# A change to a kernel

A Trainium2 kernel in raw Bass. Each change is traced through the code before it is run; then its result is given, and at the end why.

## The inputs

From the reference program:

~~~python
kernel_name = 'mk_hybrid_d2_jaxref_r8_2f08df'
~~~

The reference program's inputs, by name, type and shape:

~~~text
L0_attn_a_hidden_states: float32 [1, 1024, 256]
L0_attn_a_Wq: float32 [256, 256]
L0_attn_a_bq: float32 [256]
L0_attn_a_Wk: float32 [256, 256]
L0_attn_a_bk: float32 [256]
L0_attn_a_Wv: float32 [256, 256]
L0_attn_a_bv: float32 [256]
L0_attn_a_Wo: float32 [256, 256]
L0_attn_a_bo: float32 [256]
L0_attn_a_truth_gate: float32 [1]
L0_attn_a_balance_gate: float32 [1]
L0_attn_a_order_gate: float32 [1]
L0_attn_a_justice_gate: float32 [1]
L0_attn_a_harmony_gate: float32 [1]
L0_attn_b_Wq: float32 [256, 192]
L0_attn_b_Wk: float32 [256, 192]
L0_attn_b_Wv: float32 [256, 384]
L0_attn_b_Wa: float32 [256, 6]
L0_attn_b_Wb: float32 [256, 6]
L0_attn_b_Wg: float32 [256, 384]
L0_attn_b_Wo: float32 [384, 256]
L0_attn_b_conv_wq: float32 [192, 4]
L0_attn_b_conv_wk: float32 [192, 4]
L0_attn_b_conv_wv: float32 [384, 4]
L0_attn_b_A_log: float32 [6]
L0_attn_b_dt_bias: float32 [6]
L0_attn_b_norm_weight: float32 [64]
L0_ffn_W_up: float32 [1024, 256]
L0_ffn_W_gate: float32 [1024, 256]
L0_ffn_W_down: float32 [256, 1024]
L1_attn_a_key: float32 [2, 256, 256]
L1_attn_a_value: float32 [2, 256, 256]
L1_attn_a_Wqkv: float32 [768, 256]
L1_attn_a_Wproj: float32 [256, 256]
L1_attn_a_bproj: float32 [256]
L1_attn_b_Wqd: float32 [256, 64]
L1_attn_b_Wqu: float32 [64, 256]
L1_attn_b_Wqr: float32 [64, 1024]
L1_attn_b_Wkvd: float32 [256, 64]
L1_attn_b_Wku: float32 [64, 256]
L1_attn_b_Wvu: float32 [64, 256]
L1_attn_b_Wkr: float32 [256, 64]
L1_attn_b_Wo: float32 [256, 256]
L1_ffn_gate_w: float32 [8, 256]
L1_ffn_w_up: float32 [704, 256]
L1_ffn_w_gate: float32 [704, 256]
L1_ffn_w_down: float32 [256, 704]
L1_ffn_up_A: float32 [8, 16, 256]
L1_ffn_up_B: float32 [8, 704, 16]
L1_ffn_gate_A: float32 [8, 16, 256]
L1_ffn_gate_B: float32 [8, 704, 16]
L1_ffn_down_A: float32 [8, 16, 704]
L1_ffn_down_B: float32 [8, 256, 16]
~~~

## The kernel

This version passes the check below. Parts that the changes do not touch are left out, as marked.

~~~python
from contextlib import ExitStack
import numpy as np
import concourse.bass as bass
from concourse import mybir
F32 = mybir.dt.float32
BF16 = mybir.dt.bfloat16
U32 = mybir.dt.uint32
ALU = mybir.AluOpType
ACT = mybir.ActivationFunctionType
AX = mybir.AxisListType
P = 128
S = 1024
D = 256
NT = S // P
KT = D // P
HALF = 512
NH2 = S // HALF
HEADS = 16
HD = D // HEADS
# ... lines 20 to 25 left out
        self.XNT = self.sb("xn_features", [P, KT, S], F32)
        self.ident = self.sb("identity", [P, P], F32)
# ... lines 28 to 37 left out
        self.psum = self.ps("psum", [P, 8, HALF], F32)
# ... lines 39 to 43 left out
    def sem(self, name):
        self.n += 1
        self.sems.append(self.nc.alloc_semaphore(f"{name}_{self.n}"))
        return self.sems[-1]
# ... lines 48 to 55 left out
class Norm:
    PAIRS, BEHIND = NT // 2, 3
    def __init__(self, core, tag, scope):
        self.core, sem = core, lambda n: core.sem(f"{tag}_next_{n}")
# ... lines 60 to 62 left out
        self.xn_even, self.xn_odd, self.turned, self.taken = (
            sem(n) for n in ("xn_even", "xn_odd", "transposed", "taken"))
# ... lines 65 to 85 left out
    def act(self, act):
# ... lines 87 to 91 left out
        for p in range(self.PAIRS):
            act.wait_ge(self.mv_done, 2 * p + 2)
            act.activation(core.std[:, 2 * p:2 * p + 2], core.mv[:, 2 * p:2 * p + 2, 1], ACT.Sqrt,
                           bias=core.eps[:, 0:1]).then_inc(self.std_done, 1)
            act.wait_ge(self.shift_done, p + 1)
            act.activation(self.xn[:, 2 * p, :], core.X[:, 2 * p, :], ACT.Identity, bias=core.shift[:, 2 * p:2 * p + 1],
                           scale=core.rstd[:, 2 * p:2 * p + 1]).then_inc(self.xn_even, 1)
# ... lines 99 to 116 left out
def load_inputs(nc, core, x_dram, loads):
    X, ident = core.X, core.ident
    zeroed, made = core.sem("ident_zeroed"), core.sem("consts_made")
    x_loaded = [core.sem(f"x_loaded_{p}") for p in range(Norm.PAIRS)]
    with ExitStack() as tmp:
        norm = Norm(core, "in", tmp)
        with nc.Block() as block:
# ... lines 124 to 144 left out
            def _(pool):
# ... lines 146 to 150 left out
                pool.affine_select(out=ident[:], in_=ident[:], compare_op=ALU.not_equal, fill=1.0, base=0,
                                   pattern=[[-1, P]], channel_multiplier=1).then_inc(made, 1)
# ... lines 153 to 164 left out
def ternary_weights(nc, core, scope, w, loaded):
    scale = core.sb("ternary_scales", [P, 3], F32, scope)
# ... lines 167 to 172 left out
    absum, total, scaled, halves, low = (core.sem("ternary_" + n) for n in
# ... lines 174 to 205 left out
def ternary_ffn(nc, core, tag, weights, loads):
    scale, ups, gates, downs = weights
    X, XNT, psum = core.X, core.XNT, core.psum
    sem = lambda n: core.sem(tag + n)
# ... lines 210 to 212 left out
    with ExitStack() as tmp:
# ... lines 214 to 222 left out
        with nc.Block() as block:
# ... lines 224 to 252 left out
            def _(act):
# ... lines 254 to 259 left out
                for u in range(len(units) + 2):
                    if u < len(units):
# ... lines 262 to 264 left out
                        act.activation(sil[:, u % 2, :], psum[:, 2 * (u % 2), :], ACT.Silu,
                                       scale=scale[:, 0:1]).then_inc(act_done, 1)
# ... lines 267 to 317 left out
def attention_heads(nc, core, tag, causal, V, O, q_max, k_max, keys, queries, shift_row, exp_kw,
                    shift_dt, mask=None, head_loads=None, prep=None, rope=None):
    psum, ident = core.psum, core.ident
    sem = lambda n: core.sem(f"{tag}_{n}")
    PB = 4
# ... lines 323 to 348 left out
    with ExitStack() as tmp:
# ... lines 350 to 356 left out
        if causal:
            masked_scores = sb("masked_scores", [P, RING, P])
            masked = sem("probs_masked")
# ... lines 360 to 363 left out
        with nc.Block() as block:
            if prep:
                @block.gpsimd
                def _(pool):
                    prep.pool(pool)
                    if causal:
                        for n in range(CHUNKS):
                            c = n % NT
                            pool.wait_ge(e_done, n + 1)
                            own = pr[:, n % PB, c * P:(c + 1) * P]
                            pool.affine_select(out=own, in_=own, compare_op=ALU.is_ge, fill=0.0, base=0,
                                               pattern=[[1, P]], channel_multiplier=-1).then_inc(masked, 1)
# ... lines 376 to 380 left out
            def _(pe):
# ... lines 382 to 397 left out
                def turn(h):
                    n = turn_place(h)
                    o = psum[:, RB + n % RING, :]
                    pe.wait_ge(ring_out, n - RING + 1)
                    if h < HEADS:
                        pe.wait_ge(m_done, h + 1)
                        last = pe.transpose(o[0:NT, 2 * P:3 * P], nm[:, h % 2, :], ident[:])
                    if h >= 2:
                        pe.wait_ge(o_kept, h - 1)
                        for b in range(2):
                            last = pe.transpose(o[:, b * P:(b + 1) * P], oT[:, h % 2, b * P:(b + 1) * P], ident[:])
                    last.then_inc(ring_in, 1)
# ... lines 410 to 470 left out
            def _(dve):
                def row_max(m):
                    h, qt = m // NT, m % NT
                    for i, (a, b) in enumerate(pieces(qt)):
                        n = place(m, i)
                        o = psum[:, RB + n % RING, :]
                        own = causal and i == count[qt] - 1
# ... lines 478 to 491 left out
                def turned(h):
# ... lines 493 to 545 left out
            def _(act):
# ... lines 547 to 561 left out
                for n in range(CHUNKS):
# ... lines 563 to 570 left out
                    act.activation(pr[:, n % PB, q_from(c):],
                                   psum[:, 2 * (n % 2):2 * (n % 2) + 2, :].rearrange("p a n -> p (a n)")[:, q_from(c):],
                                   ACT.Exp, **exp_kw).then_inc(e_done, 1)
# ... lines 574 to 588 left out
def attention16(nc, core, tag, early, wv_d, wo_d, biases, gates, pos_d, next_loads):
    X, XNT, psum, ident = core.X, core.XNT, core.psum, core.ident
    sem = lambda n: core.sem(f"{tag}_{n}")
    wq, wk, first_loaded, _ = early
    with ExitStack() as tmp:
# ... lines 594 to 596 left out
        with ExitStack() as tmp2:
            sb2 = lambda n, shape, dt=F32: core.sb(n, shape, dt, tmp2)
# ... lines 599 to 619 left out
            def loads(sp):
# ... lines 621 to 629 left out
                sp.dma_start(bo[:], biases["bo"].rearrange("(a n) -> a n", a=1).broadcast_to([P, D])).then_inc(loaded, 16)
            class Prep:
# ... lines 632 to 666 left out
                def act(act):
                    def keep_full(n, half):
# ... lines 669 to 673 left out
                        scale = HD ** -0.5 if gates is None else esc[:]
                        act.activation(full[:, n % 2, half * HALF:(half + 1) * HALF],
                                       psum[:, 2 * (n % 2) + half, :], ACT.Identity,
                                       bias=bqk[:, which, f:f + 1] if gates is not None else 0.0,
                                       scale=1.0 if which else scale).then_inc(full_done, 1)
# ... lines 679 to 684 left out
                    def keep_v(t):
                        act.wait_ge(v_ready, 2 * (t // 2) + 2)
                        act.activation(V[:, t, :, 0:HD], psum[:, 4 + t // 2, (t % 2) * D:(t % 2 + 1) * D].rearrange(
                            "p (h d) -> p h d", d=HD), ACT.Copy,
                            scale=1.0 if gates is None else ebias[:, t:t + 1]).then_inc(v_done, 1)
                    if gates is not None:
# ... lines 691 to 693 left out
                        act.activation(ebias[:], ebias[:], ACT.Exp).then_inc(factor_done, 1)
# ... lines 695 to 710 left out
                def split(eng, n):
# ... lines 712 to 715 left out
                    eng.tensor_tensor(rest[:, n % 2, :], full[:, n % 2, :], parts[:, ORDER[n], 0, :],
                                      ALU.subtract).then_inc(r1, 1)
                @staticmethod
                def split_low(eng, n):
                    eng.wait_ge(mid, n + 1)
                    eng.tensor_tensor(parts[:, ORDER[n], 2, :], rest[:, n % 2, :], parts[:, ORDER[n], 1, :],
                                      ALU.subtract).then_inc(lo, 1)
                @staticmethod
                def dve(dve):
                    if gates is not None:
                        dve.wait_ge(gates_in, 1)
                        dve.tensor_scalar(ebias[:], pos[:], g3[:, 1:2], 0.05, ALU.mult, ALU.mult).then_inc(factor_in, 1)
                        dve.tensor_scalar(esc[:], g3[:, 0:1], -0.1 / HD ** 0.5, 1.0 / HD ** 0.5,
                                          ALU.mult, ALU.add).then_inc(scale_done, 1)
# ... lines 730 to 736 left out
                def pool(pool):
# ... lines 738 to 740 left out
                    else:
                        pool.wait_ge(factor_done, 1)
                        pool.tensor_copy(V[:, :, :, HD], ebias[:].unsqueeze(2).broadcast_to([P, NT, HEADS])).then_inc(pads, 1)
# ... lines 744 to 750 left out
                    for t in range(NT):
                        pool.tensor_tensor(X[:, t, :], X[:, t, :], bo[:], ALU.add).then_inc(bias_in, 1)
# ... lines 753 to 798 left out
def project_out(nc, core, tag, O, wo, next_loads, tiles=KT, OT=None):
    X, psum, ident = core.X, core.psum, core.ident
    turned, kept, ready, added = (core.sem(f"{tag}_{n}") for n in ("o_turned", "o_features", "proj", "added"))
    with ExitStack() as tmp:
        OT = core.sb("attended_features", [P, tiles, S], F32, tmp) if OT is None else OT
        norm = Norm(core, tag, tmp)
        with nc.Block() as block:
# ... lines 806 to 810 left out
            def _(pe):
                for n in range(NH2 * tiles):
                    half, f = n // tiles, n % tiles
                    if n >= 4:
                        pe.wait_ge(kept, n - 3)
                    for i in range(4):
                        t = 4 * half + i
                        last = pe.transpose(psum[:, n % 4, i * P:(i + 1) * P], O[:, t, f * P:(f + 1) * P], ident[:])
                    last.then_inc(turned, 1)
                for t in range(NT):
                    pe.wait_ge(kept, tiles * (t // 4 + 1))
# ... lines 822 to 829 left out
            def _(act):
                for n in range(NH2 * tiles):
                    half, f = n // tiles, n % tiles
                    act.wait_ge(turned, n + 1)
                    act.activation(OT[:, f, half * HALF:(half + 1) * HALF], psum[:, n % 4, :],
                                   ACT.Copy).then_inc(kept, 1)
                norm.act(act)
            @block.vector
            def _(dve):
                for t in range(NT):
                    dve.wait_ge(ready, t + 1)
                    dve.tensor_tensor(X[:, t, :], psum[:, 4 + t % 4, 0:D], X[:, t, :], ALU.add).then_inc(added, 1)
                    dve.wait_ge(added, t + 1)
                    norm.dve(dve, t)
GH, GK, GV = 6, 32, 64
QKW, VWD = GH * GK, GH * GV
FW = 2 * QKW + VWD
NF = FW // P
TAPS = 4
T32 = 32
GROUP_HEADS = (4, 2)
NG = len(GROUP_HEADS)
GCH = tuple(h * (S // P) for h in GROUP_HEADS)
# ... lines 853 to 859 stand in the diff
def gated_delta_early(core, tag, d):
    a = KT * FW
    wqkv = core.arena[:, 0:a].rearrange("p (k n) -> p k n", k=KT)
    wgab = core.arena[:, a:a + KT * GW].rearrange("p (k n) -> p k n", k=KT)
    cw = core.arena[:, EA_ARENA:EA_ARENA + NF * TAPS].rearrange("p (f t) -> p f t", t=TAPS)
    loaded = core.next_sem(tag + "_w_loaded")
    def loads(sp):
        for k in range(KT):
            sp.dma_start(wqkv[:, k, :], d["wqkv"][k * P:(k + 1) * P, :]).then_inc(loaded, 16)
            sp.dma_start(wgab[:, k, :], d["wgab"][k * P:(k + 1) * P, :]).then_inc(loaded, 16)
# ... lines 870 to 875 stand in the diff
        sb = lambda n, shape, dt=F32: core.sb(n, shape, dt, tmp)
        SG = sb("silu_gate", [P, NT, VWD])
        KBE = sb("k_beta_eg", [P, NT, GH, GK])
        YT = sb("conv_tokens", [P, NT, FW])
        by_head = lambda a, c: a.rearrange("p t (h c) -> p t h c", c=c)
        QE, KD, BV = (by_head(YT[:, :, 0:QKW], GK), by_head(YT[:, :, QKW:2 * QKW], GK), by_head(YT[:, :, 2 * QKW:], GV))
        ETH = sb("exp_total_by_row", [P, 2, NT])
        G = sb("g_sums", [P, NT, GH])
        g = sb("g", [P, NT, GH])
        wo = sb("delta_wo", [P, 3, D])
        nw = sb("norm_weight", [P, GV])
        tri = sb("upper_ones", [P, P])
        QET = sb("qe_features", [P, 2, S])
        wload = sem("wo_loaded")
        with ExitStack() as mid_scope:
            sbm = lambda n, shape, dt=F32: core.sb(n, shape, dt, mid_scope)
            PT = sbm("p_by_key", [P, GH * NT, P])
            EA = core.arena[:, 0:EA_ARENA].rearrange("p (c n) -> p c n", n=P)
# ... lines 894 to 906 left out
            def substitute(eng, n):
                step, blocks = swept[n], 4 * GCH[n]
                eng.wait_ge(t_eye, 16 * NG)
                eng.wait_ge(a_loaded[n], 16)
                for i in range(T32 - 1):
# ... lines 912 to 915 left out
                    eng.tensor_tensor(prod, MA[n][:, i, i + 1:].unsqueeze(2).broadcast_to([blocks, rows, cols]),
                                      TB[n][:, i, 0:cols].unsqueeze(1).broadcast_to([blocks, rows, cols]),
                                      ALU.mult).then_inc(step, 1)
                    eng.wait_ge(step, 2 * i + 1)
                    eng.tensor_tensor(TB[n][:, i + 1:, 0:cols], TB[n][:, i + 1:, 0:cols], prod,
                                      ALU.add).then_inc(step, 1)
                eng.wait_ge(step, 2 * (T32 - 1))
                eng.tensor_copy(MA[n][:], TB[n][:].rearrange("p t j -> p j t")).then_inc(step, 1)
            def load_a_blocks(sp, n):
                for q in range(4):
                    sp.dma_start(a_scratch[n][q].rearrange("c j t -> j c t"), EA[group(q), chunks_of(n), group(q)]
# ... lines 927 to 930 left out
            def store_t_blocks(sp, n):
                sp.wait_ge(swept[n], 2 * T32 - 1)
                for i, o in enumerate((MA, TB)):
                    sp.dma_start(t_scratch[n][i].rearrange("q c j t -> (q c) (j t)"),
                                 o[n][:].rearrange("p j t -> p (j t)")).then_inc(t_written[n], 16)
            norm_scope = ExitStack()
            sbn = lambda n, shape, dt=F32: core.sb(n, shape, dt, norm_scope)
# ... lines 938 to 944 stand in the diff
            g_spread = [sem(f"g_rows_of_head_{h}") for h in range(GH)]
            with ExitStack() as tmp2:
                sb2 = lambda n, shape, dt=F32: core.sb(n, shape, dt, tmp2)
                AB = sb2("ab", [P, NT, 2 * GH])
                dtb, alog = sb2("dt_bias", [P, GH]), sb2("a_log", [P, GH])
                head_loads = sem("dt_alog_loaded")
                with ExitStack() as tmp3:
                    sb3 = lambda n, shape, dt=F32: core.sb(n, shape, dt, tmp3)
                    wqkv, wgab, cw, loaded, _ = early
                    Y = PT[:].rearrange("p (f a) n -> p f (a n)", f=NF)
                    proj, tapped, conv = sem("proj"), sem("tap"), sem("conv")
                    silu, turned, kept = sem("silu"), sem("turned"), sem("kept")
                    gate_in, gate_out, ab_out = sem("gate_in"), sem("gate_out"), sem("ab_out")
                    tri_made = sem("tri")
                    def loads(sp):
                        sp.dma_start(wo[:], d["wo"].rearrange("(k p) n -> p k n", p=P)).then_inc(wload, 16)
                        sp.dma_start(nw[:], d["nw"].rearrange("(a n) -> a n", a=1).broadcast_to([P, GV])
                                     ).then_inc(wload, 16)
                        sp.dma_start(dtb[:], d["dt"].rearrange("(a n) -> a n", a=1).broadcast_to([P, GH])
                                     ).then_inc(head_loads, 16)
                        sp.dma_start(alog[:], d["alog"].rearrange("(a n) -> a n", a=1).broadcast_to([P, GH])
                                     ).then_inc(head_loads, 16)
                    with nc.Block() as block:
# ... lines 968 to 973 left out
                        def _(pool):
                            pool.affine_select(out=tri[:], in_=core.ones_sq[:], compare_op=ALU.is_ge, fill=0.0,
                                               base=0, pattern=[[1, P]], channel_multiplier=-1).then_inc(tri_made, 1)
                        @block.tensor
                        def _(pe):
                            pe.wait_ge(loaded, 16 * 5)
                            def project(f):
                                if f >= 2:
                                    pe.wait_ge(conv, TAPS - 1 + (TAPS - 1) * (f - 2))
                                for half in range(NH2):
                                    for k in range(KT):
                                        last = pe.matmul(psum[:, 2 * (f % 2) + half, :],
                                                         wqkv[:, k, f * P:(f + 1) * P],
                                                         XNT[:, k, half * HALF:(half + 1) * HALF],
                                                         start=(k == 0), stop=(k == KT - 1))
                                last.then_inc(proj, 1)
                            def turn(f):
                                pe.wait_ge(silu, f + 1)
                                for half in range(NH2):
                                    n = 2 * f + half
                                    if n >= 2:
                                        pe.wait_ge(kept, n - 1)
                                    for i in range(4):
                                        t = 4 * half + i
                                        last = pe.transpose(psum[:, 4 + n % 2, i * P:(i + 1) * P],
                                                            Y[:, f, t * P:(t + 1) * P], ident[:])
                                    last.then_inc(turned, 1)
# ... lines 1001 to 1017 left out
                        def _(act):
# ... lines 1019 to 1022 left out
                            for f in range(NF + 1):
                                if f < NF:
                                    act.wait_ge(proj, f + 1)
                                    act.activation(Y[:, f, :], psum[:, 2 * (f % 2):2 * (f % 2) + 2, :
                                                                    ].rearrange("p a n -> p (a n)"),
                                                   ACT.Copy, scale=cw[:, f, TAPS - 1:TAPS]).then_inc(tapped, 1)
                                if f >= 1:
                                    act.wait_ge(conv, (TAPS - 1) * f)
                                    act.activation(Y[:, f - 1, :], Y[:, f - 1, :], ACT.Silu).then_inc(silu, 1)
                                    for half in range(NH2):
                                        n = 2 * (f - 1) + half
                                        act.wait_ge(turned, n + 1)
                                        act.activation(YT[:, 4 * half:4 * half + 4, (f - 1) * P:f * P],
                                                       psum[:, 4 + n % 2, :].rearrange("p (t n) -> p t n", t=4),
                                                       ACT.Copy).then_inc(kept, 1)
# ... lines 1038 to 1041 left out
                        def _(dve):
# ... lines 1043 to 1046 left out
                            for f in range(NF):
                                dve.wait_ge(tapped, f + 1)
                                src = psum[:, 2 * (f % 2):2 * (f % 2) + 2, :].rearrange("p a n -> p (a n)")
                                for i in range(1, TAPS):
                                    if i > 1:
                                        dve.wait_ge(conv, (TAPS - 1) * f + i - 1)
                                    dve.scalar_tensor_tensor(Y[:, f, i:], src[:, 0:S - i],
                                                             cw[:, f, TAPS - 1 - i:TAPS - i], Y[:, f, i:],
                                                             ALU.mult, ALU.add).then_inc(conv, 1)
# ... lines 1056 to 1059 left out
                with ExitStack() as tmp3:
# ... lines 1061 to 1066 left out
                    sq = PT[:].rearrange("p c n -> p (c n)")[:, 0:NT * 2 * QKW].rearrange("p (t n) -> p t n", t=NT)
                    ss, r = sb3("square_sums", [P, NT, 2 * GH]), sb3("inverse_norms", [P, NT, 2 * GH])
                    ch, aux, from_act, from_pe = sem("chain"), sem("to_act"), sem("from_act"), sem("from_pe")
                    to_pe, sq_done = sem("to_pe"), sem("sq_done")
                    with nc.Block() as block:
                        @block.sync
                        def _(sp):
# ... lines 1074 to 1076 left out
                            for h in range(GH):
                                sp.dma_start(EA[:, h * NT:(h + 1) * NT, :],
                                             g_scratch.rearrange("(a t h) n -> a h t n", a=1, h=GH)[:, h].broadcast_to([P, NT, P])
                                             ).then_inc(g_spread[h], 16)
                            for n in range(NG):
                                sp.dma_start(TB[n][:].rearrange("p t j -> p (t j)"),
                                             d["eye"].rearrange("(a n) -> a n", a=1).broadcast_to([4 * GCH[n], T32 * T32])
                                             ).then_inc(t_eye, 16)
                        @block.tensor
                        def _(pe):
                            pe.wait_ge(to_pe, 1)
                            gf = g[:].rearrange("p t h -> p (t h)")
                            pe.matmul(psum[:, 0, 0:NT * GH], tri[:], gf, start=True, stop=True).then_inc(from_pe, 1)
                            pe.matmul(psum[:, 1, 0:NT * GH], core.ones_sq[:], gf, start=True, stop=True).then_inc(from_pe, 1)
# ... lines 1091 to 1096 stand in the diff
                            act.activation(eb[:], AB[:, :, GH:], ACT.Exp, scale=-1.0).then_inc(from_act, 1)
                            act.wait_ge(aux, 1)
                            act.activation(e[:], ax[:], ACT.Exp, scale=-1.0).then_inc(from_act, 1)
                            act.wait_ge(aux, 2)
                            act.activation(lnu[:], u[:], ACT.Ln).then_inc(from_act, 1)
                            act.wait_ge(aux, 3)
                            act.activation(eG[:], G[:], ACT.Exp).then_inc(from_act, 1)
                            act.activation(eT[:], psum[:, 1, 0:NT * GH].rearrange("p (t h) -> p t h", h=GH),
                                           ACT.Exp).then_inc(from_act, 1)
                            act.activation(eD[:], dd[:], ACT.Exp).then_inc(from_act, 1)
# ... lines 1107 to 1111 left out
                        def _(dve):
                            n = [0]
                            def link(i):
                                n[0] += 1
                                i.then_inc(ch, 1)
                                dve.wait_ge(ch, n[0])
                            link(dve.tensor_tensor(x[:], AB[:, :, 0:GH], dtb[:].unsqueeze(1).broadcast_to([P, NT, GH]), ALU.add))
# ... lines 1119 to 1121 left out
                            dve.reduce_sum(ss[:].rearrange("p t h -> p (t h)"),
                                           sq[:].rearrange("p t (h c) -> p (t h) c", c=GK), AX.X).then_inc(sq_done, 1)
                            dve.wait_ge(from_act, 3)
                            dve.tensor_scalar(u[:], e[:], 1.0, None, ALU.add).then_inc(aux, 1)
                            dve.wait_ge(aux, 2)
                            link(dve.tensor_scalar(du[:], u[:], 1.0, None, ALU.subtract))
                            link(dve.tensor_scalar(one[:], du[:], 0.0, None, ALU.is_equal))
                            link(dve.tensor_tensor(du[:], du[:], one[:], ALU.add))
# ... lines 1130 to 1133 left out
                            link(dve.tensor_tensor(lnu[:], lnu[:], du[:], ALU.mult))
                            link(dve.tensor_tensor(lnu[:], lnu[:], one[:], ALU.add))
                            link(dve.scalar_tensor_tensor(x[:], x[:], 0.0, lnu[:], ALU.max, ALU.add))
                            dve.scalar_tensor_tensor(g[:], x[:], -1.0, ea[:].unsqueeze(1).broadcast_to([P, NT, GH]),
                                                     ALU.mult, ALU.mult).then_inc(to_pe, 1)
                            link(dve.tensor_scalar(eb[:], eb[:], 1.0, None, ALU.add))
                            link(dve.reciprocal(beta[:], eb[:]))
                            dve.wait_ge(from_pe, 2)
# ... lines 1142 to 1147 stand in the diff
                                rows = slice(32 * (h % 4), 32 * (h % 4) + 32)
                                link(dve.tensor_copy(ETH[rows, h // 4, :], eT[rows, :, h]))
                            rq, rk = r[:, :, 0:GH], r[:, :, GH:]
                            link(dve.tensor_scalar(fk[:, 0], rq, GK ** -0.5, None, ALU.mult))
                            link(dve.tensor_tensor(fk[:, 1], fk[:, 0], eG[:], ALU.mult))
                            link(dve.tensor_tensor(fk[:, 2], rk, beta[:], ALU.mult))
                            link(dve.tensor_tensor(fk[:, 3], fk[:, 2], eG[:], ALU.mult))
                            link(dve.tensor_tensor(fk[:, 4], rk, eD[:], ALU.mult))
                            for out, src, f in ((KN, KD, rk), (KB, KD, fk[:, 2]), (QN, QE, fk[:, 0])):
                                dve.tensor_tensor(out[:], src, f.unsqueeze(3).broadcast_to([P, NT, GH, GK]), ALU.mult)
            with ExitStack() as tmp2:
# ... lines 1159 to 1167 stand in the diff
                turns += [(QET, QE, f, half) for f in range(2) for half in range(NH2)]
                EACH = 3
                pairs = [((h, half), (h + 1, half)) for h in range(0, GH, 2) for half in range(NH2)]
                blocks = [b for pair in pairs for b in pair]
                slot = lambda n: psum[:, 2 + 2 * (n % 3):4 + 2 * (n % 3), :].rearrange("p a (j w n) -> p a j w n", j=2, w=2)
                of = lambda b: slice(NT * b[0] + 4 * b[1], NT * b[0] + 4 * b[1] + 4)
                with nc.Block() as block:
                    @block.sync
                    def _(sp):
                        sp.wait_ge(a_done, NH2 * GROUP_HEADS[0])
# ... lines 1178 to 1189 stand in the diff
                            o, i, f, half = turns[n]
                            w = P if f == 0 else QKW - P
                            if n >= 2:
                                pe.wait_ge(kept, n - 1)
                            if n == 4 * EACH:
                                pe.wait_ge(scaled, 1)
                            for j in range(4):
                                t = 4 * half + j
# ... lines 1198 to 1204 stand in the diff
                                pe.wait_ge(a_done, 2 * n - 1)
                            for j in range(4):
                                cols = slice((4 * half + j) * P, (4 * half + j + 1) * P)
                                for i, (h, _) in enumerate(pairs[n]):
                                    rows = slice(32 * (h % 4), 32 * (h % 4) + 32)
                                    last = pe.matmul(slot(2 * n + i)[:, j // 2, j % 2], KNT[rows, f, cols],
# ... lines 1211 to 1222 stand in the diff
                            o, i, f, half = turns[n]
                            w = P if f == 0 else QKW - P
                            act.wait_ge(turned, n + 1)
                            act.activation(o[0:w, f, half * HALF:(half + 1) * HALF], psum[0:w, n % 2, :],
                                           ACT.Copy).then_inc(kept, 1)
# ... lines 1228 to 1260 stand in the diff
            with ExitStack() as tmp2:
                sb2 = lambda n, shape, dt=F32: core.sb(n, shape, dt, tmp2)
                T64 = sb2("t_first_half", [P, GH * NT, P // 2])
                X32 = sb2("a_times_t", [P, NBT, CB, T32])
                zeroed = sem("zeroed")
                placed = [sem(f"t_blocks_placed_{n}") for n in range(NG)]
                x_in, x_kept, y_in, w_in, w_kept = (sem(n) for n in ("x_in", "x_kept", "y_in", "w_in", "w_kept"))
# ... lines 1268 to 1276 left out
                with nc.Block() as block:
# ... lines 1278 to 1293 left out
                    def _(pe):
                        def w_features(b):
                            pe.wait_ge(y64_kept, b + 1)
                            for u in range(UB * b, UB * (b + 1)):
# ... lines 1298 to 1301 left out
                                for j in range(4):
                                    t = 4 * half + j
                                    last = pe.matmul(psum[rows, 6 + u % 2, j * P:(j + 1) * P], KBE[:, t, h, :],
                                                     TT[:, h * NT + t, :], start=True, stop=True)
                                last.then_inc(w_in, 1)
                        def x32(b):
# ... lines 1308 to 1312 left out
                            for i, c in enumerate(chunks(b)):
# ... lines 1314 to 1350 left out
                    def _(act):
                        def keep_w(b):
                            for u in range(UB * b, UB * (b + 1)):
# ... lines 1354 to 1356 left out
                                act.activation(nWT[rows, h // 4, half * HALF:(half + 1) * HALF],
                                               psum[rows, 6 + u % 2, :], ACT.Copy, scale=-1.0).then_inc(w_kept, 1)
                        for o in (TT[hi, :, lo], TT[group(1), :, group(0)], TT[group(3), :, group(2)],
                                  T64[group(0), :, group(1)]):
                            rows, _, n = o.shape
                            act.activation(o, core.ones_sq[P - rows:, 0:n].unsqueeze(1).broadcast_to([rows, GH * NT, n]),
                                           ACT.Copy, scale=0.0).then_inc(zeroed, 1)
# ... lines 1364 to 1387 left out
            with ExitStack() as tmp2:
                sb2 = lambda n, shape, dt=F32: core.sb(n, shape, dt, tmp2)
                St = sb2("state", [P, 2, GV])
                SD = EA.rearrange("p c n -> p (c n)")[:, 0:16 * GV].rearrange("p (a f h n) -> p a f h n", a=2, f=2, h=4)
                own = sb2("own_block", [P, 4, GV])
# ... lines 1393 to 1397 left out
                with nc.Block() as block:
                    @block.sync
                    def _(sp):
                        sp.dma_start(own[:].rearrange("p a n -> p (a n)"), d["own"]).then_inc(own_in, 16)
# ... lines 1402 to 1435 left out
                    def _(dve):
# ... lines 1437 to 1441 left out
                        for t in range(NT):
# ... lines 1443 to 1450 left out
                            for f, (w, nh) in enumerate(WID):
                                dve.scalar_tensor_tensor(St[0:w, f, :], St[0:w, f, :], ETH[0:w, f, t:t + 1],
                                                         psum[0:w, 4 + t % 2, f * GV:(f + 1) * GV],
                                                         ALU.mult, ALU.add).then_inc(s_done, 1)
# ... lines 1455 to 1457 left out
                            for f, (w, nh) in enumerate(WID):
                                dve.tensor_tensor(SD[0:w, (t + 1) % 2, f, 0:nh, :], St[0:w, f, :].unsqueeze(1).broadcast_to([w, nh, GV]),
                                                  own[0:w, 0:nh, :], ALU.mult).then_inc(blocked, 1)
# ... lines 1461 to 1465 left out
            with ExitStack() as tmp2:
                sb2 = lambda n, shape, dt=F32: core.sb(n, shape, dt, tmp2)
                sq = EA.rearrange("p c n -> p (c n)")[:, 0:NT * VWD].rearrange("p (t n) -> p t n", t=NT)
                ms, rr = sb2("o_mean_squares", [P, NT * GH]), sb2("o_inverse_rms", [P, NT * GH])
                ch, sw, to_act, from_act = sem("norm_chain"), sem("gate_weighted"), sem("rms_in"), sem("rms_out")
                with nc.Block() as block:
                    @block.gpsimd
                    def _(pool):
                        for t in range(NT):
                            pool.tensor_tensor(SG[:, t].rearrange("p (h c) -> p h c", c=GV),
                                               SG[:, t].rearrange("p (h c) -> p h c", c=GV),
                                               nw[:].unsqueeze(1).broadcast_to([P, GH, GV]), ALU.mult).then_inc(sw, 1)
# ... lines 1478 to 1482 left out
                    def _(dve):
                        n = [0]
                        def link(i):
                            n[0] += 1
                            i.then_inc(ch, 1)
                            dve.wait_ge(ch, n[0])
                        link(dve.tensor_tensor(sq[:], O[:], O[:], ALU.mult))
                        link(dve.reduce_sum(ms[:], sq[:].rearrange("p t (h c) -> p (t h) c", c=GV), AX.X))
                        dve.tensor_scalar(ms[:], ms[:], 1.0 / GV, RMS_EPS, ALU.mult, ALU.add).then_inc(to_act, 1)
# ... lines 1492 to 1533 left out
def routed_ffn(nc, core, tag, w, router_loaded, loaded, all_loaded, next_loads, out_dram=None):
    X, XNT, psum, ident = core.X, core.XNT, core.psum, core.ident
    sem = lambda n: core.sem(f"{tag}_{n}")
    with ExitStack() as tmp:
# ... lines 1538 to 1543 left out
        with ExitStack() as tmp2:
            sb2 = lambda n, shape, dt=F32: core.sb(n, shape, dt, tmp2)
# ... lines 1546 to 1550 left out
            lg_in, lg_out, top, idx, ch = sem("logits"), sem("logits_kept"), sem("top"), sem("index"), sem("chain")
            pmax, gmax, dif, ex, tot, tot_in = sem("part_max"), sem("all_max"), sem("dif"), sem("exp"), sem("part_sum"), sem("total")
            wide, turned, kept = sem("wide"), sem("turned"), sem("kept")
# ... lines 1554 to 1570 left out
            with nc.Block() as block:
                @block.tensor
                def _(pe):
# ... lines 1574 to 1582 left out
                    def base(p):
# ... lines 1584 to 1604 left out
                    for kind in range(2):
                        pe.wait_ge(wide, kind + 1)
                        for k in range(TOPK):
                            for half in range(NH2):
                                if n >= 2:
                                    pe.wait_ge(kept, n - 1)
# ... lines 1611 to 1613 left out
                                last.then_inc(turned, 1)
                                n += 1
                    for p, k in steps:
# ... lines 1617 to 1619 left out
                        if (p, k) == (2, 0):
                            pe.wait_ge(kept, 2 * TOPK * NH2)
# ... lines 1622 to 1637 left out
                def _(pool):
                    pool.wait_ge(pmax, 1)
                    pool.partition_all_reduce(gm[:], pm[:], P, bass.bass_isa.ReduceOp.max).then_inc(gmax, 1)
                    for p, (half, f) in enumerate(pairs):
                        cols = kept_in(half)
                        pool.wait_ge(hid, at[p, 1] + 1)
                        pool.tensor_tensor(MX[:, f, cols], H[:, 0, f, cols], H[:, 1, f, cols],
                                           ALU.add).then_inc(mixed, 1)
                @block.scalar
                def _(act):
                    act.wait_ge(dif, 1)
                    act.activation(ev[:], ev[:], ACT.Exp).then_inc(ex, 1)
# ... lines 1650 to 1800 left out
def latent_attention(nc, core, tag, d, early, next_loads):
    X, XNT, psum, ident = core.X, core.XNT, core.psum, core.ident
    sem = lambda n: core.sem(f"{tag}_{n}")
    SC = float(1.0 / np.sqrt(np.float32(HD + RD)))
    w1, wplain, first_loaded, _ = early
    with ExitStack() as tmp:
# ... lines 1807 to 1809 left out
        with ExitStack() as tmpA:
# ... lines 1811 to 1843 left out
            class Prep:
# ... lines 1845 to 1943 left out
                def pool(pool):
# ... lines 1945 to 1950 left out
                    pool.affine_select(out=mQ[:], in_=mQ[:], compare_op=ALU.is_ge, fill=NEG, base=0,
                                       pattern=[[-1, P]], channel_multiplier=1).then_inc(masks_made, 1)
# ... lines 1953 to 1961 left out
            class Rope:
# ... lines 1963 to 1986 left out
                def add(pool, h, half):
# ... lines 1988 to 2066 left out
def build(nc, a, out):
    with ExitStack() as ctx:
        core = Core(nc, ctx)
        of = lambda prefix: {k[2:]: a[k] for k in a if k.startswith(prefix)}
# ... lines 2071 to 2156 left out
~~~

## The check

Each version is built for the chip and then run in the instruction-level simulator with its race detector on. The run must end, and the outputs must be finite and agree with the reference within bounds. A version can fail by a data race, a semaphore race, a deadlock, NaN or inf, wrong values, a read of memory that it has not written, or a refusal by the build. The simulator fills memory that was never written with NaN and refuses most reads of bytes that still belong to an earlier tile.

## Change 1, to the kernel above

~~~diff
--- before.py
+++ after.py
@@ -853,7 +853,7 @@
 GFIRST = (0, GCH[0])
 NBT = 3
 CB = GH * (S // P) // NBT
-MASKED = -30000.0
+MASKED = -1e30
 RMS_EPS = 1e-5
 GW = VWD + 2 * GH
 EA_ARENA = GH * NT * P
@@ -870,6 +870,9 @@
         sp.dma_start(cw.rearrange("p f t -> p (f t)"), d["conv"]).then_inc(loaded, 16)
     return wqkv, wgab, cw, loaded, loads
 def gated_delta(nc, core, tag, d, early):
+    def keep_busy(pe, bank_of, n):
+        for _ in range(n):
+            pe.matmul(psum[:, bank_of, :], ident[:], XNT[:, 0, 0:HALF], start=True, stop=True)
     X, XNT, psum, ident = core.X, core.XNT, core.psum, core.ident
     sem = lambda n: core.sem(f"{tag}_{n}")
     with ExitStack() as tmp:
@@ -938,7 +941,7 @@
             KN, KB = sbn("k_normed", [P, NT, GH, GK]), sbn("k_beta", [P, NT, GH, GK])
             QN = sbn("q_normed", [P, NT, GH, GK])
             fk = sbn("key_factors", [P, 5, NT, GH])
-            beta = sbn("beta", [P, NT, GH])
+            beta, nG = sbn("beta", [P, NT, GH]), sbn("minus_g_sums", [P, NT, GH])
             GT = sbn("g_sums_rows", [NT * GH, P])
             g_scratch = nc.dram_tensor("gd_g_sums", (NT * GH, P), F32, kind="Internal").ap()
             gt_in, gt_kept, g_stored = sem("g_rows_in"), sem("g_rows_kept"), sem("g_rows_stored")
@@ -1091,6 +1094,8 @@
                             pe.wait_ge(aux, 3)
                             pe.transpose(psum[0:NT * GH, 2, 0:P], G[:].rearrange("p t h -> p (t h)"), ident[:]
                                          ).then_inc(gt_in, 1)
+                            pe.wait_ge(ch, 22)
+                            keep_busy(pe, 7, 8)
                         @block.scalar
                         def _(act):
                             act.activation(ea[:], alog[:], ACT.Exp).then_inc(from_act, 1)
@@ -1142,6 +1147,7 @@
                             link(dve.tensor_copy(G[:], psum[:, 0, 0:NT * GH].rearrange("p (t h) -> p t h", h=GH)))
                             dve.tensor_tensor(dd[:], psum[:, 1, 0:NT * GH].rearrange("p (t h) -> p t h", h=GH), G[:],
                                               ALU.subtract).then_inc(aux, 1)
+                            dve.tensor_scalar(nG[:], G[:], -1.0, None, ALU.mult)
                             dve.wait_ge(from_act, 8)
                             link(dve.reciprocal(r[:], ss[:]))
                             for h in range(GH):
@@ -1159,9 +1165,8 @@
                 sb2 = lambda n, shape, dt=F32: core.sb(n, shape, dt, tmp2)
                 KNT = sb2("kn_features", [P, 2, S])
                 QKT = sb2("qn_kb_features", [P, 2, 2, S])
-                mask = sb2("zero_or_masked", [P, P])
-                turned, kept, masked = sem("qk_turned"), sem("qk_kept"), sem("mask_made")
-                e_sub, e_exp = sem("e_sub"), sem("e_exp")
+                turned, kept = sem("qk_turned"), sem("qk_kept")
+                e_exp, e_masked = sem("e_exp"), sem("e_masked")
                 pa_in, p_done, a_done, scaled = sem("p_and_a_in"), sem("p_done"), sem("a_done"), sem("scaled")
                 turns = [(o, i, f, half) for f in range(2) for half in range(NH2)
                          for o, i in ((KNT, KN[:]), (QKT[:, 0], QN[:]), (QKT[:, 1], KB[:]))]
@@ -1178,12 +1183,24 @@
                         load_a_blocks(sp, 0)
                     @block.gpsimd
                     def _(pool):
-                        pool.tensor_scalar(mask[:], tri[:], -MASKED, MASKED, ALU.mult, ALU.add).then_inc(masked, 1)
-                        for i, (o, src, f, w) in enumerate(((QE, QE, fk[:, 1], GK), (KBE[:], KD, fk[:, 3], GK))):
+                        def select(n):
+                            pool.wait_ge(g_spread[blocks[n][0]], 16)
+                            own = EA[:, of(blocks[n])]
+                            pool.affine_select(out=own, in_=own, compare_op=ALU.is_ge, fill=MASKED, base=0,
+                                               pattern=[[0, 4], [1, P]], channel_multiplier=-1).then_inc(e_masked, 1)
+                        def scale(o, src, f, w):
                             pool.tensor_tensor(o, src, f.unsqueeze(3).broadcast_to([P, NT, GH, w]), ALU.mult).then_inc(scaled, 1)
+                        for n in range(4):
+                            select(n)
+                        scale(QE, QE, fk[:, 1], GK)
+                        for n in range(4, 6):
+                            select(n)
+                        scale(KBE[:], KD, fk[:, 3], GK)
+                        for n in range(6, len(blocks)):
+                            select(n)
                         pool.wait_ge(scaled, 2)
-                        for o, f, w in ((KD, fk[:, 4], GK), (BV, beta[:], GV)):
-                            pool.tensor_tensor(o, o, f.unsqueeze(3).broadcast_to([P, NT, GH, w]), ALU.mult).then_inc(scaled, 1)
+                        scale(KD, KD, fk[:, 4], GK)
+                        scale(BV, BV, beta[:], GV)
                     @block.tensor
                     def _(pe):
                         def turn(n):
@@ -1198,7 +1215,7 @@
                                 last = pe.transpose(psum[0:w, n % 2, j * P:(j + 1) * P],
                                                     i[:, t].rearrange("p h c -> p (h c)")[:, f * P:f * P + w], ident[:])
                             last.then_inc(turned, 1)
-                        def p_and_a(n):
+                        def p_and_a(n, between):
                             f, half = pairs[n][0][0] // 4, pairs[n][0][1]
                             pe.wait_ge(kept, EACH * (2 * f + half + 1))
                             if n >= 1:
@@ -1211,12 +1228,12 @@
                                                      QKT[rows, :, f, cols], start=True, stop=True)
                                     if j == 3:
                                         last.then_inc(pa_in, 1)
+                                if j < len(between):
+                                    turn(between[j])
                         for n in range(EACH):
                             turn(n)
                         for n in range(len(pairs)):
-                            p_and_a(n)
-                            for m in range(EACH * (n + 1), min(EACH * (n + 2), len(turns))):
-                                turn(m)
+                            p_and_a(n, range(EACH * (n + 1), min(EACH * (n + 2), len(turns))))
                     @block.scalar
                     def _(act):
                         def keep(n):
@@ -1228,33 +1245,25 @@
                         for n in range(EACH):
                             keep(n)
                         for n, b in enumerate(blocks):
-                            act.wait_ge(e_sub, n + 1)
-                            act.activation(EA[:, of(b)], EA[:, of(b)], ACT.Exp).then_inc(e_exp, 1)
+                            h, half = b
+                            act.wait_ge(e_masked, n + 1)
+                            for t in range(4 * half, 4 * half + 4):
+                                last = act.activation(EA[:, NT * h + t], EA[:, NT * h + t], ACT.Exp, bias=nG[:, t, h:h + 1])
+                            last.then_inc(e_exp, 1)
                             if n % 2 == 0:
                                 for m in range(EACH * (n // 2 + 1), min(EACH * (n // 2 + 2), len(turns))):
                                     keep(m)
                     @block.vector
                     def _(dve):
-                        dve.wait_ge(masked, 1)
-                        for n in range(len(blocks) + 1):
-                            if n < len(blocks):
-                                h, half = blocks[n]
-                                dve.wait_ge(g_spread[h], 16)
-                                for j in range(4):
-                                    c = NT * h + 4 * half + j
-                                    last = dve.scalar_tensor_tensor(EA[:, c], EA[:, c], G[:, 4 * half + j, h:h + 1], mask[:],
-                                                                    ALU.subtract, ALU.min)
-                                last.then_inc(e_sub, 1)
-                            if n >= 1:
-                                c = of(blocks[n - 1])
-                                four = lambda a: a.rearrange("p (a j) n -> p a j n", a=2)
-                                dve.wait_ge(e_exp, n)
-                                dve.wait_ge(pa_in, n)
-                                dve.tensor_tensor(four(PT[:, c]), slot(n - 1)[:, :, :, 0], four(EA[:, c]),
-                                                  ALU.mult).then_inc(p_done, 1)
-                                dve.wait_ge(p_done, n)
-                                dve.scalar_tensor_tensor(four(EA[:, c]), slot(n - 1)[:, :, :, 1], -1.0, four(EA[:, c]),
-                                                         ALU.mult, ALU.mult).then_inc(a_done, 1)
+                        four = lambda a: a.rearrange("p (a j) n -> p a j n", a=2)
+                        for n, b in enumerate(blocks):
+                            c = of(b)
+                            dve.wait_ge(e_exp, n + 1)
+                            dve.wait_ge(pa_in, n + 1)
+                            dve.tensor_tensor(four(PT[:, c]), slot(n)[:, :, :, 0], four(EA[:, c]), ALU.mult).then_inc(p_done, 1)
+                            dve.wait_ge(p_done, n + 1)
+                            dve.scalar_tensor_tensor(four(EA[:, c]), slot(n)[:, :, :, 1], -1.0, four(EA[:, c]),
+                                                     ALU.mult, ALU.mult).then_inc(a_done, 1)
             norm_scope.close()
             TT = core.sb("t_inverse_transposed", [P, GH * NT, P], F32, mid_scope)
             nWT = core.sb("minus_w_features", [P, 2, S], F32, mid_scope)
~~~

### Trace

1. The diff, hunk by hunk.
   - `MASKED` goes from -30000.0 to -1e30.
   - `keep_busy` is new: matmuls of `ident` and `XNT` into one PSUM bank.
   - `nG` is new, [P, NT, GH] F32 in `norm_scope`.
   - PE in the factor block gains `pe.wait_ge(ch, 22)` and `keep_busy(pe, 7, 8)`.
   - DVE gains `tensor_scalar(nG[:], G[:], -1.0, ...)`.
   - `mask`, `masked` and `e_sub` go, and `e_masked` comes.
   - Pool gets `select(n)` on `EA` and a reordered `scale`.
   - PE puts `turn` between the `j` steps of `p_and_a`.
   - ACT applies Exp per chunk with bias `nG`.
   - DVE loses its subtract and min.

2. `keep_busy` is defined above `X, XNT, psum, ident = ...`. Are the names unbound? They are closure variables of `gated_delta`, read only when the helper is called, long after the assignment. The shapes are ident [128,128], moving operand [128,512] and output 512 fp32, which is exactly one 2 KiB bank, as the Trainium skill's PSUM page requires.

3. Can `ch` reach 22? The printed links count:
   - x: 1
   - du, one, du: 3
   - lnu, lnu, x: 3
   - eb and beta: 2
   - G: 1
   - r: 1
   - ETH loop, h = 0..5: 6
   - `fk`: 5

   The sum is 22 without the hidden lines 1119-1121 and 1130-1133, which can only add. The wait is therefore reachable. Only DVE increments `ch`, each time waiting before the next, so no second incrementer can meet the wait. DVE needs `from_pe` 2 from PE, and ACT's side may need `gt_in`. Both stand before the new wait in the PE stream, so there is no cycle.

4. Does bank 7 collide? This block's printed PSUM use is banks 0, 1 and 2. In the next block `slot(2)` covers banks 6 and 7, written by PE in program order after the block boundary, with `start=True`. Nothing reads the dummy result. `XNT` and `ident` have no writer in the printed lines of this block.

5. `nG` is written after `link(... G ...)`, so its DVE read of `G` is waited for. It has no increment. Its reader is ACT in the next `nc.Block()`. The `KN`/`KB`/`QN` writes at the end of this same block also carry no increment and are read by PE in the next one, so the block boundary is what orders such pairs. The line `dve.wait_ge(from_act, 8)` is untouched. Space: `nG` adds 8*6*4 = 192 B per partition. `mask` frees 512 B in the later scope. The full total cannot be formed.

6. Pool `select`. `blocks` has 12 entries: (0,0),(1,0),(0,1),(1,1),(2,0),... The loops cover 0..3, 4..5 and 6..11, giving 12 increments of `e_masked` in block order. For n=0, `g_spread[0]` ≥ 16 is the full count of the one DMA that fills EA chunks 0..7. For n=4 it is `g_spread[2]`, and for n=11 `g_spread[5]`. The operand is SBUF [P,4,128] and the pattern [[0,4],[1,P]] has the same extents. The value j - p ≥ 0 keeps, otherwise the fill is -1e30. `tri` was made with the same predicate, so the kept half is the same.

7. Are the values right? Before, it was exp(min(row - G[p], 0 or -30000)). Now it is exp(row + nG[p]), with -1e30 in the masked half. `nG` is exactly -G, and the ScalarE page gives func(scale*in + bias). Chunk c = NT*h + t uses `nG[:, t, h:h+1]`, matching the former `G[:, 4*half+j, h:h+1]`. Masked: exp(-1e30) = 0. Kept: `g` is -1 times a softplus times exp(alog), so it is never positive. Hence G[n] ≤ G[p] for n ≥ p, apart from rounding. Losing the min against 0 costs no overflow, and masked positive differences are filled before Exp.

8. Ordering on EA. The DMA goes to Pool by `g_spread`, Pool to ACT by `act.wait_ge(e_masked, n + 1)`, and ACT to DVE by `e_exp` n+1. Only the fourth activation increments. The PSUM page calls the ScalarE queue strict FIFO, and the four write separate chunks. The last increment therefore follows the other three. DVE then writes PT, waits for `p_done`, and rewrites EA. Later selects touch other chunks.

9. Pool `scale`. QE is scaled after select 3, KBE after select 5, then `wait_ge(scaled, 2)` stands before KD is rewritten, which closes KBE's read of KD. PE's `if n == 4 * EACH: pe.wait_ge(scaled, 1)` still means QE, since it is the first increment. Pool waits only for DMAs and itself, so it cannot join a cycle.

10. Can PE now stall before `pa_in`? In pair 0, `turn(3)` waits for kept 2, `turn(4)` for kept 3 and `turn(5)` for kept 4. ACT keeps 0..2 first, does block 0's Exp (needing only `e_masked` 1), then keeps 3. ACT no longer depends on DVE, so kept 4 arrives.
    - Pair 1: kept ≥ 6 and a_done ≥ 1. `turn(8)` needs kept 7, given after block 2's Exp, which needs `e_masked` 3.
    - Pair 3: turns 12..14. `turn(12)` needs kept 11 and scaled 1. ACT keeps 9..11 after block 4 (`e_masked` 5), which Pool reaches freely.
    - Pair 4: kept ≥ 9, a_done ≥ 7, and `between` is [15].
    - Pair 5: kept ≥ 12, a_done ≥ 9, and `range(18, 16)` is empty.

    Every wait is met.

11. Do interleaved turns overwrite anything? They write banks 0 and 1, guarded by `kept` n-1. The slots are banks 2..7. Pair n reuses the slots of blocks 2n-3 and 2n-2, and a_done ≥ 2n-1 covers both. For pair 1 that is slot 2 (new) and slot 0, block 0 done. ACT's keep(3) writes KNT half 1 while pair 0 reads half 0, so the columns are disjoint. Transposes and row-tiled matmuls never share a bank. `turn` has its own `f` and `half`, so the caller's stay intact.

12. Leftover names: the printed lines of `gated_delta` no longer use `mask`, `masked` or `e_sub`. Whether `MASKED` has a user in left-out lines is not shown.

13. Nothing found fails. The riskiest new access is ACT's in-place Exp on EA after Pool's select, closed by `act.wait_ge(e_masked, n + 1)`. Next is PE's wait on `ch`, closed by 22 visible links. Residual risk lies in the builder's view of the zero-step pattern and in the 192 B. The forecast is a pass.

Verdict before the run: it passes the check (chance of passing: 87 in 100).

### Result

The version passed the check. It also gave the right result on a Trainium2 chip.

## Why change 1 passed

A near version produced NaN or inf:

~~~text
NonfiniteError: dt.float32@arena_12_set+2048:[[7440, 128], [1, 128]]_acted has 85 nonfinite elements, 0.518798828125%
~~~

From that version to this one:

~~~diff
--- before.py
+++ after.py
@@ -854,4 +854,5 @@
 NBT = 3
 CB = GH * (S // P) // NBT
+MASKED = -1e30
 RMS_EPS = 1e-5
 GW = VWD + 2 * GH
@@ -1184,7 +1185,7 @@
                     def _(pool):
                         def select(n):
-                            pool.wait_ge(e_exp, n + 1)
+                            pool.wait_ge(g_spread[blocks[n][0]], 16)
                             own = EA[:, of(blocks[n])]
-                            pool.affine_select(out=own, in_=own, compare_op=ALU.is_ge, fill=0.0, base=0,
+                            pool.affine_select(out=own, in_=own, compare_op=ALU.is_ge, fill=MASKED, base=0,
                                                pattern=[[0, 4], [1, P]], channel_multiplier=-1).then_inc(e_masked, 1)
                         def scale(o, src, f, w):
@@ -1246,5 +1247,5 @@
                         for n, b in enumerate(blocks):
                             h, half = b
-                            act.wait_ge(g_spread[h], 16)
+                            act.wait_ge(e_masked, n + 1)
                             for t in range(4 * half, 4 * half + 4):
                                 last = act.activation(EA[:, NT * h + t], EA[:, NT * h + t], ACT.Exp, bias=nG[:, t, h:h + 1])
@@ -1258,5 +1259,5 @@
                         for n, b in enumerate(blocks):
                             c = of(b)
-                            dve.wait_ge(e_masked, n + 1)
+                            dve.wait_ge(e_exp, n + 1)
                             dve.wait_ge(pa_in, n + 1)
                             dve.tensor_tensor(four(PT[:, c]), slot(n)[:, :, :, 0], four(EA[:, c]), ALU.mult).then_inc(p_done, 1)
~~~

The easiest break is overflow. `EA` holds the running sums of `g` spread by column, and Exp adds `bias=nG[:, t, h:h+1]`. `g` is never positive, so where j < p the difference is positive and can be large. The old DVE line capped it with `mask[:]` and `ALU.min`, and the change removes that. What holds now is `fill=MASKED` under `ALU.is_ge`, run before Exp and ordered by `act.wait_ge(e_masked, n + 1)`. Exp then sees about -1e30 there and gives 0. The bias `nG` is finite and far too small to lift -1e30 toward 0.

The near version ran Exp first, gated only by `g_spread[h]`, and filled with 0.0 afterwards. Its message names an `_acted` value of shape 128 by 128, one chunk of `EA`, with 85 nonfinite elements, 85/16384 = 0.5188 %. That fits inf from unmasked j < p entries, likely the far ones. The later fill would have replaced them, but the checker judges the activation output itself. The rule comes from the message: a nonfinite activation output on the way fails, even if overwritten later. The four differing places, `MASKED`, Pool's wait and fill, ACT's wait and DVE's wait, are exactly the swap of order.

The trace in hindsight. The forecast was right. Step 7 decided it: "masked positive differences are filled before Exp", with step 8 giving the semaphore chain. Recounted: 22 visible links on `ch`, 12 increments of `e_masked`, `nG` 192 B, pair 4 with `between` [15], pair 5 empty. Step 3's "ACT's side may need `gt_in`" and step 7's softplus form rest partly on left-out lines; step 4's claim that nothing writes `XNT` covers printed lines only. The pass settles the doubts about the zero-step pattern, the 192 B and unseen users of removed names. Step 13 named the very access whose order the near version breaks, though as an ordering risk; the overflow reason stands in step 7.

To carry over. When a change moves a mask relative to an Exp, or removes a min before it, find the sign and size of the argument in the masked half and, where it can overflow, check that the fill is ordered before the Exp. Where that argument is positive and large enough to overflow Exp, a fill afterwards leaves an inf on the way that this check rejects.
